# A change to a kernel

A Trainium2 kernel in raw Bass. Each change is traced through the code before it is run; then its result is given, and at the end why.

## The inputs

From the reference program:

~~~python
kernel_name = 'mk_seq_postln_d1_jaxref_r8_f21b35'
~~~

The reference program's inputs, by name, type and shape:

~~~text
L0_attn_x: float32 [8, 512, 128]
L0_attn_Wq: float32 [128, 128]
L0_attn_bq: float32 [128]
L0_attn_Wk: float32 [128, 128]
L0_attn_bk: float32 [128]
L0_attn_Wv: float32 [128, 128]
L0_attn_bv: float32 [128]
L0_attn_Wo: float32 [128, 128]
L0_attn_bo: float32 [128]
L0_ffn_wf: float32 [128, 128]
L0_ffn_uf: float32 [128, 128]
L0_ffn_bf: float32 [128]
L0_ffn_wi: float32 [128, 128]
L0_ffn_ui: float32 [128, 128]
L0_ffn_bi: float32 [128]
L0_ffn_wc: float32 [128, 128]
L0_ffn_uc: float32 [128, 128]
L0_ffn_bc: float32 [128]
L0_ffn_wo: float32 [128, 128]
L0_ffn_uo: float32 [128, 128]
L0_ffn_bo: float32 [128]
L0_ffn_in_c: float32 [128]
~~~

## The kernel

This version passes the check below. Parts that the changes do not touch are left out, as marked.

~~~python
from contextlib import ExitStack
import concourse.bass as bass
from concourse import mybir
ALU = mybir.AluOpType
ACT = mybir.ActivationFunctionType
F32 = mybir.dt.float32
F32R = mybir.dt.float32r
T = 8
N = 512
D = 128
C = N // D
DZ = D + 1
H = C // 2
STEPS = [(0, 0, C), (1, 0, C), (2, 0, C), (3, 0, C), (4, 0, H), (5, 0, H), (4, H, C), (6, 0, H),
         (7, 0, H), (5, H, C), (6, H, C), (7, H, C)]
FULL_PERIODS = 6
UNITS = [(0, 2, 0), (2, 2, 0), (4, 2, 0), (6, 2, 0), (0, 2, H), (2, 2, H), (4, 2, H), (6, 1, H), (7, 1, H)]
DVE_NORM = [1, 1, 2, 2, 2, 3, 0, 2, 2]
IN_PSUM = (6, 7, 8)
SHARED_LN = (0, 6)
BIAS_BY_PE = 4
FIRST_SPLIT = 5
VAR_BY_POOL = (0, 1, 2)
DIRECT = (0, 4)
PRELOADED = (5, 6, 7, 8)
LN_EPS = 1e-5
Z_EPS = 1e-6
WK_T, WQ_T = range(2)
WV, WO_T = range(2)
GATES = 3
BQ, BF, BI, BC, C0, BV = range(6)
COLS = 6
BK_ROW, BOUT_ROW = range(2)
HIGH, LOW, ONE = 0, 32, 64
WARM_UP = 8
def build(nc, x, xt, w_kq, w_vo_in, w_gate, w_out, rows, att_row, out):
    with ExitStack() as ctx:
        def sb(name, shape, dt=F32):
            return ctx.enter_context(nc.sbuf_tensor(name, shape, dt))
        def bank(name):
            return ctx.enter_context(nc.psum_tensor(name, [D, N], F32))
        def sem(name):
            return ctx.enter_context(nc.semaphore(name))
        x_rows = sb("x_rows", [D, T, C, D])
        x_cols = sb("x_cols", [D, T, C, D])
        wkq = sb("wkq", [D, 2 * D + COLS])
        wvo_in = sb("wvo_in", [D, 2, D])
        wgate = sb("wgate", [D, 2 * GATES, D])
        wout = sb("wout", [D, 2, D])
        col = wkq[:, 2 * D:]
        row = sb("row", [LOW + 1, 2, D])
        batt = sb("batt", [D, D])
        bk_wide = sb("bk_wide", [D, D])
        ident = sb("ident", [D, D])
        ones_r = sb("ones_r", [D, D], F32R)
        minus_half = sb("minus_half", [D, C])
        minus_one = sb("minus_one", [D, 1])
        half_b = sb("half_b", [D, 2])
        s0 = sb("s0", [D, 1])
        first_b = sb("first_b", [D, GATES])
        wgate_hi = sb("wgate_hi", [D, 2 * GATES, D], F32R)
        wgate_lo = sb("wgate_lo", [D, 2 * GATES, D], F32R)
        uo_half = sb("uo_half", [D, D])
        bv_wide = sb("bv_wide", [D, D])
        w_vo = sb("w_vo", [D, D])
        bias_z = sb("bias_z", [D, DZ])
        eps_z = sb("eps_z", [D, DZ])
        row_hi = sb("row_hi", [LOW + 1, 2, D], F32R)
        row_parts = sb("row_parts", [D, 2, D], F32R)
        table = sb("table", [D, 1])
        ident_r = sb("ident_r", [D, D], F32R)
        g_hi = sb("g_hi", [D, H * D], F32R)
        g_lo = sb("g_lo", [D, H * D], F32R)
        k_exp = sb("k_exp", [D, 2, C, D])
        k_rows = sb("k_rows", [D, 2, C, D])
        wq_hi = sb("wq_hi", [D, D], F32R)
        wq_lo = sb("wq_lo", [D, D], F32R)
        x_hi = sb("x_hi", [D, N], F32R)
        x_lo = sb("x_lo", [D, N], F32R)
        q_exp = sb("q_exp", [D, 2, N])
# ... lines 81 to 105 left out
        ps_f, ps_i, ps_c = bank("ps_f"), bank("ps_i"), bank("ps_c")
        ps_x1 = bank("ps_x1")
        ps_ctx = ctx.enter_context(nc.psum_tensor("ps_ctx", [D, 2, N], F32))
# ... lines 109 to 129 left out
        y_small_ok = sem("y_small_ok")
        st_ok, var_ok, rstd_ok, x1_ok = sem("st_ok"), sem("var_ok"), sem("rstd_ok"), sem("x1_ok")
        var2_ok, shift_ok = sem("var2_ok"), sem("shift_ok")
        minus_mean1_ok, shift1_ok, x1_act_ok = sem("minus_mean1_ok"), sem("shift1_ok"), sem("x1_act_ok")
        x1t_mm, x1c_ok, x1hi_ok, x1lo_ok = sem("x1t_mm"), sem("x1c_ok"), sem("x1hi_ok"), sem("x1lo_ok")
        f_mm, i_mm, c_mm = sem("f_mm"), sem("i_mm"), sem("c_mm")
        f_ok, i_ok, c_ok = sem("f_ok"), sem("i_ok"), sem("c_ok")
        keep_ok, new_ok, s_ok = sem("keep_ok"), sem("new_ok"), sem("s_ok")
        shi_ok = [sem(f"shi_ok{k}") for k in range(len(STEPS))]
        slo_ok = [sem(f"slo_ok{k}") for k in range(len(STEPS))]
        psum_w_mm = sem("psum_w_mm")
        out_mm, h_ok, w_ok, y2_ok, stored = sem("out_mm"), sem("h_ok"), sem("w_ok"), sem("y2_ok"), sem("stored")
        y2_act_ok = sem("y2_act_ok")
        g_pre_ok = sem("g_pre_ok")
        ident_r_ok, g_mm, g_hi_ok, g_lo_ok = sem("ident_r_ok"), sem("g_mm"), sem("g_hi_ok"), sem("g_lo_ok")
        block = ctx.enter_context(nc.Block())
        def small(a):
            return ps_k[:, 0:DZ] if a == T - 1 else ps_ctx[:, 1, 2 * DZ:3 * DZ]
        def ctx_of(b, half):
            if b < T - 1:
                return ctx_view[:, half]
            tile = ps_q[:, 0:2 * DZ] if half else ps_k[:, DZ:3 * DZ]
            return tile.rearrange("p (c d) -> p c d", d=DZ)
        def second_half(k):
            return STEPS[k][1] == H
        def before_in_bank(k):
            return max((j for j in range(k) if second_half(j) == second_half(k)), default=None)
        def dve_chunks(b):
            return range(H) if b in SHARED_LN else range(C)
        def x1_done(b, c):
            return sum(len(dve_chunks(j)) for j in range(b)) + c + 1
        def x1_low_done(t, c1):
            return t + 2 if t == T - 1 and c1 == C else t + 1
        def mean_of(n, c):
            return stats[:, n, c, 1:2]
        def rows_of(dram, t):
            return dram[t].rearrange("(p c) d -> p c d", c=C)
        def columns(k):
            _, c0, c1 = STEPS[k]
            return slice(c0 * D, c1 * D)
        def step_before(k):
            t, c0, _ = STEPS[k]
            return max(j for j in range(k) if STEPS[j][0] == t - 1 and STEPS[j][1] <= c0 < STEPS[j][2])
        def state(t):
            return s[:, t % 2].rearrange("p c d -> p (c d)")
        def blocks(u):
            t0, nt, c0 = UNITS[u]
            return [(t, c) for t in range(t0, t0 + nt) for c in (c0, c0 + 1)]
        def part_of(tile, u, t_first=0):
            t0, nt, c0 = UNITS[u]
            return tile[:, t_first + t0:t_first + t0 + nt, c0:c0 + H]
        def periods():
            for n in range(FULL_PERIODS):
                yield n + 1, n, n - 1 if n >= 1 else None, n - 2 if n >= 2 else None
        def sum_of(u):
            nt = UNITS[u][1]
            if u in IN_PSUM:
                return unit_bank[u][:, 0:nt * H * D].rearrange("p (t c d) -> p t c d", c=H, d=D)
            return part_of(x1, u)
        def act_norms(units):
            return sum(len(blocks(u)) - DVE_NORM[u] for u in range(units))
        @block.sync
        def _(sp):
            sp.dma_start(x_cols[:, 0], xt[0]).then_inc(x_cols_in[0], 16)
            sp.dma_start(row[:], rows.partition_broadcast(LOW + 1)).then_inc(row_in, 16)
            sp.dma_start(x_rows[:, 0], rows_of(x, 0)).then_inc(x_rows_in[0], 16)
            for t in range(1, T):
                sp.dma_start(x_cols[:, t], xt[t]).then_inc(x_cols_in[t], 16)
                sp.dma_start(x_rows[:, t], rows_of(x, t)).then_inc(x_rows_in[t], 16)
                if t == 1:
                    sp.dma_start(wgate[:], w_gate).then_inc(gate_in, 16)
                    sp.dma_start(bk_wide[:], rows[BK_ROW].partition_broadcast(D)).then_inc(bk_in, 16)
                if t == 3:
                    sp.dma_start(wout[:], w_out).then_inc(out_in, 16)
            for u, (t0, nt, c0) in enumerate(UNITS):
                sp.wait_ge(y2_ok, sum(DVE_NORM[:u + 1]))
                sp.wait_ge(y2_act_ok, act_norms(u + 1))
                sp.dma_start(out[t0:t0 + nt].rearrange("t (p c) d -> p t c d", c=C)[:, :, c0:c0 + H],
                             part_of(x1, u)).then_inc(stored, 16)
            sp.wait_ge(stored, 16 * len(UNITS))
        @block.gpsimd
        def _(pool):
            nc.gpsimd.memset(minus_one[:], -1.0).then_inc(minus_one_ok, 1)
            nc.gpsimd.memset(ident[:], 0.0).then_inc(pool_c, 1)
            nc.gpsimd.memset(minus_half[:], -0.5).then_inc(pool_c, 1)
            pool.wait_ge(pool_c, 2)
            nc.gpsimd.affine_select(out=ident[:], in_=ident[:], compare_op=ALU.not_equal, fill=1.0, base=0,
                                    pattern=[[-1, D]], channel_multiplier=1).then_inc(ident_ok, 1)
            def key_sums(a):
                pool.wait_ge(k_ok, a + 1)
                if a >= 1:
                    pool.wait_ge(k_sum_ok, a)
                nc.gpsimd.tensor_tensor(k_pair[:], k_rows[:, a % 2, 0:C // 2], k_rows[:, a % 2, C // 2:C],
                                        ALU.add).then_inc(k_pair_ok, 1)
                pool.wait_ge(k_pair_ok, a + 1)
                if a >= 2:
                    pool.wait_ge(kvo_mm, a - 1)
                nc.gpsimd.tensor_tensor(k_sum[:, a % 2], k_pair[:, 0], k_pair[:, 1], ALU.add).then_inc(k_sum_ok, 1)
            def reciprocal_root(b):
                pool.wait_ge(var_ok, b + 1)
                nc.gpsimd.tensor_tensor(rstd[:, b], var_eps[:, b], minus_half[:], ALU.pow).then_inc(rstd_ok, 1)
            def first_shift(b):
                pool.wait_ge(minus_mean1_ok, SHARED_LN.index(b) + 1)
                pool.wait_ge(rstd_ok, b + 1)
                nc.gpsimd.tensor_tensor(shift[:, b, H:C], minus_mean[:, b, H:C], rstd[:, b, H:C],
                                        ALU.mult).then_inc(shift1_ok, 1)
            def key_bias():
                pool.wait_ge(bk_in, 16)
                nc.gpsimd.tensor_scalar(bk_wide[:], bk_wide[:], 1.0, None, ALU.add).then_inc(bk_ok, 1)
            def second_variance(u):
                t0, nt, c0 = UNITS[u]
                pool.wait_ge(st_ok, T + u + 1)
                nc.gpsimd.tensor_scalar(part_of(var_eps, u, T), stats[:, T + t0:T + t0 + nt, c0:c0 + H, 2], 1.0 / D,
                                        LN_EPS, ALU.mult, ALU.add).then_inc(var2_ok, 1)
            def second_root(u):
                if u in VAR_BY_POOL:
                    pool.wait_ge(var2_ok, u + 1)
                else:
                    pool.wait_ge(var_ok, T + u - len(VAR_BY_POOL) + 1)
                nt = UNITS[u][1]
                nc.gpsimd.tensor_tensor(part_of(rstd, u, T), part_of(var_eps, u, T),
                                        minus_half[:, 0:nt * H].rearrange("p (t c) -> p t c", c=H),
                                        ALU.pow).then_inc(rstd_ok, 1)
            def state_low(k):
                pool.wait_ge(shi_ok[k], 1)
                t, part = STEPS[k][0], columns(k)
                nc.gpsimd.tensor_tensor(s_lo[:, t % 2, part], state(t)[:, part], s_hi[:, t % 2, part].bitcast(F32),
                                        ALU.subtract).then_inc(slo_ok[k], 1)
            def halve_weights():
                pool.wait_ge(gate_in, 16)
                nc.gpsimd.tensor_scalar(wgate[:, GATES:], wgate[:, GATES:], 0.5, None, ALU.mult).then_inc(halved_ok, 1)
            def halve_out_weight():
                pool.wait_ge(out_in, 16)
                nc.gpsimd.tensor_scalar(uo_half[:], wout[:, 1], 0.5, None, ALU.mult).then_inc(uo_ok, 1)
            key_sums(0)
            for k, a, b, t in periods():
                if t is not None and t >= 1:
                    pool.wait_ge(s_ok, t)
                    key_sums(a)
                    state_low(t - 1)
                if b is not None:
                    reciprocal_root(b)
                    if b in SHARED_LN:
# ... lines 273 to 288 left out
            halve_out_weight()
            for u in range(len(UNITS)):
                if u in VAR_BY_POOL:
                    second_variance(u)
                second_root(u)
        @block.tensor
        def _(pe):
            def warm_up():
                pe.wait_ge(ones_ok, 1)
                for _ in range(WARM_UP):
                    nc.tensor.matmul(ps_f[:], ones_r[:], ones_r[:].unsqueeze(1).to_broadcast([D, C, D]),
                                     start=True, stop=True)
            def keys(a):
# ... lines 302 to 313 left out
                if a >= BIAS_BY_PE:
                    mm.then_inc(k_mm, 1)
                    return
                if a == 0:
                    pe.wait_ge(rows_ok, 1)
                nc.tensor.matmul(ps_k[:], ones_r[:], row_parts[:, BK_ROW].unsqueeze(1).to_broadcast([D, C, D]),
                                 start=False, stop=True, skip_group_check=True).then_inc(k_mm, 1)
            def queries(a):
                if a >= 1:
                    pe.wait_ge(q_relu_ok, a)
                if a >= FIRST_SPLIT:
# ... lines 325 to 330 left out
                    nc.tensor.matmul(ps_q[:], wq_hi[:], x_lo[:], start=False, stop=True,
                                     skip_group_check=True).then_inc(q_mm, 1)
                    return
                nc.tensor.matmul(ps_q[:], wkq[:, WQ_T * D:(WQ_T + 1) * D], x_cols[:, a].rearrange("p c d -> p (c d)"),
                                 start=True, stop=True).then_inc(q_mm, 1)
            def keys_x(a):
                pe.wait_ge(x_rows_in[a], 16)
                pe.wait_ge(k_ok, a + 1)
                if 1 <= a < T - 1:
                    pe.wait_ge(y_small_ok, a)
                for c in range(C):
                    mm = nc.tensor.matmul(small(a)[:, 0:D], x_rows[:, a, c], k_rows[:, a % 2, c],
                                          start=(c == 0), stop=(c == C - 1))
                mm.then_inc(xk_mm, 1)
            def key_values(a):
                if a == 0:
                    pe.wait_ge(bias_z_ok, 1)
                    pe.wait_ge(w_vo_ok, 1)
                pe.wait_ge(k_sum_ok, a + 1)
                pe.wait_ge(xk_ok, a + 1)
                nc.tensor.matmul(small(a), k_sum[:, a % 2], bias_z[:], start=True, stop=False, skip_group_check=True)
                nc.tensor.matmul(small(a)[:, 0:D], xk[:, a % 2], w_vo[:], start=False, stop=True,
                                 skip_group_check=True).then_inc(kvo_mm, 1)
            def context(b):
                pe.wait_ge(q_ok, b + 1)
                pe.wait_ge(kvo_ok, b + 1)
                if 1 <= b < T - 1:
                    pe.wait_ge(y_ok, b)
                for c in range(C):
                    mm = nc.tensor.matmul(ctx_of(b, c // 2)[:, c % 2], q_cols[:, b % 2, c], kvo[:, b % 2],
                                          start=True, stop=True, skip_group_check=True)
                mm.then_inc(ctx_mm, 1)
            def x1_turned(b):
                if b == 0:
                    pe.wait_ge(ident_ok, 1)
                if b >= 1:
                    pe.wait_ge(x1c_ok, b)
                for c in range(C):
                    if c in dve_chunks(b):
                        pe.wait_ge(x1_ok, x1_done(b, c))
                    else:
                        pe.wait_ge(x1_act_ok, SHARED_LN.index(b) * H + c - H + 1)
                    mm = nc.tensor.transpose(ps_x1[:, c * D:(c + 1) * D], x1[:, b, c], ident[:])
                mm.then_inc(x1t_mm, 1)
            gates = [(f_ok, f_mm), (i_ok, i_mm), (c_ok, c_mm)]
            def gate_x_high(g, k):
                ps, used = gate_bank[second_half(k)][g], gates[g][0]
                t, part = STEPS[k][0], columns(k)
                if k == 0:
                    pe.wait_ge(split_lo, 1)
                elif before_in_bank(k) is not None:
                    pe.wait_ge(used, before_in_bank(k) + 1)
                elif g == 0:
                    pe.wait_ge(y_ok, T - 1)
                elif g == 1:
                    pe.wait_ge(y_small_ok, T - 1)
                else:
                    pe.wait_ge(y_ok, T)
                pe.wait_ge(x1hi_ok, t + 1)
# ... lines 390 to 393 left out
            def gate_x_low(g, k):
                ps, done = gate_bank[second_half(k)][g], gates[g][1]
                t, part = STEPS[k][0], columns(k)
                pe.wait_ge(x1lo_ok, x1_low_done(t, STEPS[k][2]))
                mm = nc.tensor.matmul(ps[:, part], wgate_hi[:, g], x1_lo[:, t, part], start=False, stop=(t == 0),
                                      skip_group_check=True)
                if t == 0:
                    mm.then_inc(done, 1)
            def gates_x(k):
                for g in range(GATES):
                    gate_x_high(g, k)
                for g in range(GATES):
                    gate_x_low(g, k)
# ... lines 407 to 419 left out
            def gates_x_high(k):
                for g in range(GATES):
                    gate_x_high(g, k)
            def gates_x_low(k):
                for g in range(GATES):
                    gate_x_low(g, k)
            def gates_s(k):
                for g in range(GATES):
                    gate_s(g, k)
            def out_x(u):
                ps = unit_bank[u]
                first_done = STEPS.index((T - 1, 0, H)) + 1
                if u == 0:
                    pe.wait_ge(out_in, 16)
                    pe.wait_ge(y_small_ok, T)
                if u == 1:
                    pe.wait_ge(f_ok, first_done)
                if u == 2:
                    pe.wait_ge(c_ok, first_done)
                if u == 4:
                    pe.wait_ge(w_ok, 1)
                pe.wait_ge(x1c_ok, T if u >= 3 else UNITS[u][0] + UNITS[u][1])
                if u in PRELOADED:
                    pe.wait_ge(g_pre_ok, PRELOADED.index(u) + 1)
                for j, (t, c) in enumerate(blocks(u)):
                    mm = nc.tensor.matmul(ps[:, j * D:(j + 1) * D], x1_cols[:, t, c], wout[:, 0],
                                          start=(j == 0 and u not in PRELOADED), stop=(u in PRELOADED),
                                          skip_group_check=True)
                if u in PRELOADED:
                    mm.then_inc(out_mm, 1)
                    return
                if u == 0 or u not in DIRECT:
                    return
                out_bias(u)
            def out_bias(u):
                ps, n = unit_bank[u], len(blocks(u))
                nc.tensor.matmul(ps[:, 0:n * D], ones_r[:], row_parts[:, BOUT_ROW].unsqueeze(1).to_broadcast([D, n, D]),
                                 start=False, stop=False, skip_group_check=True)
            def out_s(u):
                ps = unit_bank[u]
                if u == 0:
                    pe.wait_ge(uo_ok, 1)
                pe.wait_ge(s_ok, len(STEPS) if UNITS[u][2] else STEPS.index((T - 1, 0, H)) + 1)
                n = len(blocks(u))
                for j, (_, c) in enumerate(blocks(u)):
                    mm = nc.tensor.matmul(ps[:, j * D:(j + 1) * D], s[:, (T - 1) % 2, c], uo_half[:],
                                          start=False, stop=(j == n - 1), skip_group_check=True)
                mm.then_inc(out_mm, 1)
            def out_g(h):
                ps = g_bank[h]
                if h == 0:
                    pe.wait_ge(i_ok, STEPS.index((T - 1, 0, H)) + 1)
                else:
                    pe.wait_ge(g_lo_ok, 1)
                pe.wait_ge(uo_ok, 1)
                pe.wait_ge(s_ok, len(STEPS) if h else STEPS.index((T - 1, 0, H)) + 1)
                for j in range(H):
                    nc.tensor.matmul(ps[:, j * D:(j + 1) * D], s[:, (T - 1) % 2, h * H + j], uo_half[:],
# ... lines 478 to 480 left out
            def add_g(u):
                ps, nt = unit_bank[u], UNITS[u][1]
                if u == 1:
                    pe.wait_ge(ident_r_ok, 1)
                pe.wait_ge(g_hi_ok, 1)
                nc.tensor.matmul(ps[:, 0:nt * H * D], ident_r[:], g_hi[:].unsqueeze(1).to_broadcast([D, nt, H * D]),
                                 start=False, stop=False, skip_group_check=True)
                pe.wait_ge(g_lo_ok, 1)
                nc.tensor.matmul(ps[:, 0:nt * H * D], ident_r[:], g_lo[:].unsqueeze(1).to_broadcast([D, nt, H * D]),
                                 start=False, stop=True, skip_group_check=True).then_inc(out_mm, 1)
            def add_x1(u):
                t0, nt, c0 = UNITS[u]
                ps = unit_bank[u]
                pe.wait_ge(h_ok, u + 1)
                for j in range(nt):
                    mm = nc.tensor.matmul(ps[:, j * H * D:(j + 1) * H * D], ident[:],
                                          x1[:, t0 + j, c0:c0 + H].rearrange("p c d -> p (c d)"),
                                          start=False, stop=True, skip_group_check=True)
                mm.then_inc(psum_w_mm, 1)
            def setup_attention():
                pe.wait_ge(vo_in, 16)
                nc.tensor.matmul(ps_i[:, 0:D], wvo_in[:, WV], wvo_in[:, WO_T], start=True, stop=True,
                                 skip_group_check=True).then_inc(setup_mm, 1)
                pe.wait_ge(vecs_ok, 1)
                nc.tensor.matmul(ps_x1[:, 0:D], bv_wide[:], wvo_in[:, WO_T], start=True, stop=True,
                                 skip_group_check=True).then_inc(setup_mm, 1)
            def setup_gates():
                pe.wait_ge(halved_ok, 1)
                pe.wait_ge(s0_ok, 1)
                for g in range(GATES):
                    mm = nc.tensor.matmul(ps_c[:, g:g + 1], wgate[:, GATES + g], s0[:],
                                          start=True, stop=True, skip_group_check=True)
                mm.then_inc(setup_mm, 1)
# ... lines 514 to 517 left out
            for k, a, b, t in periods():
# ... lines 519 to 531 left out
                if t == 0:
# ... lines 533 to 539 left out
                    gate_x_low(2, t)
                    context(a)
                    continue
                if t is not None:
                    gates_x(t)
                    keys_x(a)
                    gate_s(0, t)
                key_values(a)
                if a == 1:
                    setup_gates()
                if t is not None:
                    gate_s(1, t)
                    gate_s(2, t)
                context(a)
                if b >= 2:
                    x1_turned(b)
            keys(7)
            queries(7)
            gates_x(4)
            keys_x(6)
            gate_s(0, 4)
            key_values(6)
            keys_x(7)
            gate_s(1, 4)
            gate_s(2, 4)
            context(6)
            key_values(7)
            x1_turned(5)
            context(7)
            gates_x(5)
            gates_s(5)
            gates_x(6)
            gates_s(6)
            x1_turned(6)
            out_x(0)
            gates_x(7)
            gates_s(7)
            x1_turned(7)
            gates_x(9)
            gates_x_high(8)
            out_bias(0)
            gates_x_low(8)
            gates_s(8)
            gates_s(9)
            out_x(1)
            out_s(0)
            out_g(0)
            gates_x(10)
            gates_s(10)
            add_g(1)
            out_x(2)
            add_g(2)
            gates_x(11)
            gates_s(11)
            out_x(3)
            add_g(3)
            out_x(4)
            out_g(1)
            out_s(4)
            out_x(5)
            out_x(6)
            out_x(7)
            out_x(8)
            add_x1(6)
            add_x1(7)
            add_x1(8)
        @block.scalar
        def _(act):
            act.dma_start(wkq[:], w_kq).then_inc(kq_in, 16)
            act.dma_start(wvo_in[:], w_vo_in).then_inc(vo_in, 16)
            act.dma_start(batt[:], att_row.partition_broadcast(D)).then_inc(batt_in, 16)
            act.wait_ge(minus_one_ok, 1)
            nc.scalar.activation(table[:], minus_one[:], ACT.Exp)
            def key_exp(a):
                act.wait_ge(k_mm, a + 1)
                nc.scalar.activation(k_exp[:, a % 2].rearrange("p c d -> p (c d)"), ps_k[:], ACT.Exp,
                                     bias=minus_one[:, 0:1]).then_inc(k_exp_ok, 1)
            def query_exp(a):
                act.wait_ge(q_mm, a + 1)
                nc.scalar.activation(q_exp[:, a % 2], ps_q[:], ACT.Exp, bias=col[:, BQ:BQ + 1]).then_inc(q_exp_ok, 1)
                nc.scalar.activation(q_relu[:, a % 2], ps_q[:], ACT.Relu, bias=col[:, BQ:BQ + 1]).then_inc(q_relu_ok, 1)
            def tanh(g, done, k, made, out_tile, scale, bias, ok):
                ps, part = gate_bank[second_half(k)][g], columns(k)
                act.wait_ge(done, k + 1)
                if k >= 1:
                    act.wait_ge(made, step_before(k) + 1)
                nc.scalar.activation(out_tile[:, part], ps[:, part], ACT.Tanh, bias=bias, scale=scale).then_inc(ok, 1)
            def forget_tanh(k):
                tanh(0, f_mm, k, keep_ok, th_f, 0.5, half_b[:, 0:1] if k else first_b[:, 0:1], f_ok)
            def input_tanh(k):
                tanh(1, i_mm, k, new_ok, th_i, 0.5, half_b[:, 1:2] if k else first_b[:, 1:2], i_ok)
                tanh(2, c_mm, k, new_ok, th_c, 1.0, col[:, BC:BC + 1] if k else first_b[:, 2:3], c_ok)
            def gates_tanh(k):
                forget_tanh(k)
                input_tanh(k)
            def state_high(k):
                act.wait_ge(s_ok, k + 1)
                t, part = STEPS[k][0], columns(k)
                nc.scalar.activation(s_hi[:, t % 2, part], state(t)[:, part], ACT.Copy).then_inc(shi_ok[k], 1)
            def g_high():
                act.wait_ge(g_mm, 1)
                nc.scalar.activation(g_hi[:], g_bank[0], ACT.Copy).then_inc(g_hi_ok, 1)
            def preload(u):
                nt = UNITS[u][1]
                act.wait_ge(g_mm, 2)
                if u == 5:
                    act.wait_ge(w_ok, 2)
                if u == 6:
                    act.wait_ge(w_ok, 3)
                nc.scalar.activation(unit_bank[u][:, 0:nt * H * D].rearrange("p (t m) -> p t m", t=nt),
                                     g_bank[1].unsqueeze(1).to_broadcast([D, nt, H * D]),
                                     ACT.Copy).then_inc(g_pre_ok, 1)
            def out_tanh(u):
                ps, n = unit_bank[u], len(blocks(u)) * D
                act.wait_ge(out_mm, u + 1)
                nc.scalar.activation(ps[:, 0:n], ps[:, 0:n], ACT.Tanh).then_inc(h_ok, 1)
            def normalise(u):
                act.wait_ge(shift_ok, u + 1)
                for t, c in blocks(u)[DVE_NORM[u]:]:
                    nc.scalar.activation(x1[:, t, c], sum_of(u)[:, t - UNITS[u][0], c - UNITS[u][2]], ACT.Identity,
                                         bias=shift[:, t, c:c + 1], scale=rstd[:, T + t, c:c + 1]).then_inc(y2_act_ok, 1)
            def first_normalise(b):
                act.wait_ge(shift1_ok, SHARED_LN.index(b) + 1)
                for c in range(H, C):
                    nc.scalar.activation(x1[:, b, c], x1[:, b, c], ACT.Identity, bias=shift[:, b, c:c + 1],
                                         scale=rstd[:, b, c:c + 1]).then_inc(x1_act_ok, 1)
            def key_bias(a):
                if a == BIAS_BY_PE:
                    act.wait_ge(bk_ok, 1)
                act.wait_ge(k_ok, a)
                nc.scalar.activation(ps_k[:].rearrange("p (c d) -> p c d", d=D),
                                     bk_wide[:].unsqueeze(1).to_broadcast([D, C, D]), ACT.Copy).then_inc(k_bias_ok, 1)
            def x_high(a):
                act.wait_ge(x_cols_in[a], 16)
                if a > FIRST_SPLIT:
                    act.wait_ge(q_mm, a)
                    act.wait_ge(x_lo_ok, a - FIRST_SPLIT)
                nc.scalar.activation(x_hi[:], x_cols[:, a].rearrange("p c d -> p (c d)"),
                                     ACT.Copy).then_inc(x_hi_ok, 1)
            def xk_copy(a):
                act.wait_ge(xk_mm, a + 1)
                nc.scalar.activation(xk[:, a % 2], small(a)[:, 0:D], ACT.Copy).then_inc(xk_ok, 1)
            def x1_high(b):
                act.wait_ge(x1t_mm, b + 1)
                nc.scalar.activation(x1_hi[:, b], ps_x1[:], ACT.Copy).then_inc(x1hi_ok, 1)
            def x1_whole(b):
                act.wait_ge(x1lo_ok, x1_low_done(b, C))
                nc.scalar.activation(x1_cols[:, b].rearrange("p c d -> p (c d)"), ps_x1[:],
                                     ACT.Copy).then_inc(x1c_ok, 1)
            act.wait_ge(kq_in, 16)
            key_exp(0)
            query_exp(0)
            act.wait_ge(setup_mm, 1)
            nc.scalar.activation(w_vo[:], ps_i[:, 0:D], ACT.Copy).then_inc(w_vo_ok, 1)
            act.wait_ge(ident_ok, 1)
            nc.scalar.activation(ident_r[:], ident[:], ACT.Copy).then_inc(ident_r_ok, 1)
            nc.scalar.activation(wq_hi[:], wkq[:, WQ_T * D:(WQ_T + 1) * D], ACT.Copy).then_inc(wq_hi_ok, 1)
            for k, a, b, t in periods():
                if a == 0:
                    xk_copy(a)
                key_exp(k)
                if a == 1:
                    xk_copy(a)
                    act.wait_ge(halved_ok, 1)
                    nc.scalar.activation(wgate_hi[:, GATES:2 * GATES], wgate[:, GATES:2 * GATES],
                                         ACT.Copy).then_inc(split_hi, 1)
                if t is not None and t >= 1:
                    state_high(t - 1)
                if t is not None:
                    x1_whole(t)
                if a == 2:
                    xk_copy(a)
                query_exp(k)
                if b == 0:
                    first_normalise(b)
                if a == 0:
                    act.wait_ge(gate_in, 16)
                    nc.scalar.activation(wgate_hi[:, 0:GATES], wgate[:, 0:GATES], ACT.Copy).then_inc(split_hi, 1)
                if k + 1 >= FIRST_SPLIT:
                    x_high(k + 1)
                if a > 2:
                    xk_copy(a)
                if t is not None:
                    forget_tanh(t)
                    key_bias(k + 1)
                    input_tanh(t)
                if b is not None:
                    x1_high(b)
            key_exp(7)
            state_high(3)
            x1_whole(4)
            query_exp(7)
            xk_copy(6)
            forget_tanh(4)
            xk_copy(7)
            input_tanh(4)
            x1_high(5)
            state_high(4)
            x1_whole(5)
            gates_tanh(5)
            first_normalise(6)
            x1_high(6)
            state_high(5)
            gates_tanh(6)
            x1_whole(6)
            gates_tanh(7)
            x1_high(7)
            state_high(7)
            state_high(6)
            gates_tanh(8)
            x1_whole(7)
            gates_tanh(9)
            out_tanh(0)
            state_high(9)
            g_high()
            gates_tanh(10)
            out_tanh(1)
            state_high(10)
            out_tanh(2)
            normalise(0)
            gates_tanh(11)
            out_tanh(3)
            normalise(1)
            preload(5)
            out_tanh(4)
            preload(6)
            out_tanh(5)
            preload(7)
            preload(8)
            out_tanh(6)
            normalise(2)
            out_tanh(7)
            out_tanh(8)
            normalise(3)
            normalise(4)
            normalise(5)
            normalise(6)
        @block.vector
        def _(dve):
            def setup():
                nc.vector.memset(ones_r[:].bitcast(F32), 1.0).then_inc(ones_ok, 1)
                nc.vector.memset(row_parts[:].bitcast(F32), 0.0).then_inc(dve_c, 1)
                nc.vector.memset(bias_z[:], 1.0).then_inc(dve_c, 1)
                nc.vector.memset(eps_z[:], Z_EPS).then_inc(dve_c, 1)
                dve.wait_ge(dve_c, 3)
                nc.vector.memset(row_parts[ONE:ONE + 1, BK_ROW].bitcast(F32), 1.0).then_inc(dve_c, 1)
                dve.wait_ge(dve_c, 4)
                dve.wait_ge(row_in, 16)
                nc.vector.tensor_copy(row_hi[LOW:LOW + 1], row[LOW:LOW + 1]).then_inc(dve_c, 1)
                nc.vector.tensor_copy(row_parts[HIGH:HIGH + 1], row[HIGH:HIGH + 1]).then_inc(dve_c, 1)
                dve.wait_ge(dve_c, 6)
                nc.vector.tensor_tensor(row_parts[LOW:LOW + 1], row[LOW:LOW + 1], row_hi[LOW:LOW + 1].bitcast(F32),
                                        ALU.subtract).then_inc(rows_ok, 1)
                dve.wait_ge(kq_in, 16)
                dve.wait_ge(ones_ok, 1)
                nc.vector.tensor_scalar(bv_wide[:], ones_r[:].bitcast(F32), col[:, BV:BV + 1], None,
                                        ALU.mult).then_inc(vecs_ok, 1)
                nc.vector.tensor_scalar(half_b[:], col[:, BF:BI + 1], 0.5, None, ALU.mult).then_inc(dve_c, 1)
                nc.vector.tensor_scalar(s0[:], col[:, C0:C0 + 1], 2.0, None, ALU.mult).then_inc(s0_ok, 1)
            def setup_products():
                dve.wait_ge(batt_in, 16)
                nc.vector.tensor_scalar(eps_z[:, 0:D], batt[:], Z_EPS, None, ALU.mult).then_inc(eps_z_ok, 1)
                dve.wait_ge(setup_mm, 2)
                nc.vector.tensor_tensor(bias_z[:, 0:D], ps_x1[:, 0:D], batt[:], ALU.add).then_inc(bias_z_ok, 1)
            def first_biases():
                dve.wait_ge(setup_mm, 3)
                nc.vector.tensor_tensor(first_b[:], ps_c[:, 0:GATES], col[:, BF:BC + 1], ALU.add).then_inc(first_b_ok, 1)
                dve.wait_ge(first_b_ok, 1)
                nc.vector.tensor_scalar(first_b[:, 0:2], first_b[:, 0:2], 0.5, None, ALU.mult).then_inc(first_b_ok, 1)
            def split_low():
                dve.wait_ge(split_hi, 1)
                nc.vector.tensor_tensor(wgate_lo[:, 0:GATES], wgate[:, 0:GATES], wgate_hi[:, 0:GATES].bitcast(F32),
                                        ALU.subtract).then_inc(split_lo, 1)
            def split_state_low():
                dve.wait_ge(split_hi, 2)
                nc.vector.tensor_tensor(wgate_lo[:, GATES:], wgate[:, GATES:], wgate_hi[:, GATES:].bitcast(F32),
                                        ALU.subtract).then_inc(split_s_lo, 1)
            def statistics(b):
                for c in range(0, C, 2):
                    st = nc.vector.bn_stats(stats[:, b, c:c + 2].rearrange("p c m -> p (c m)"),
                                            x1[:, b, c:c + 2].rearrange("p c d -> p d c"))
                st.then_inc(st_ok, 1)
            def variance(b):
                dve.wait_ge(st_ok, b + 1)
                nc.vector.tensor_scalar(var_eps[:, b], stats[:, b, :, 2], 1.0 / D, LN_EPS, ALU.mult,
                                        ALU.add).then_inc(var_ok, 1)
                if b in SHARED_LN:
                    nc.vector.tensor_scalar(minus_mean[:, b, H:C], stats[:, b, H:C, 1], -1.0, None,
                                            ALU.mult).then_inc(minus_mean1_ok, 1)
            def normalise(b):
                dve.wait_ge(rstd_ok, b + 1)
                for c in dve_chunks(b):
                    nc.vector.tensor_scalar(x1[:, b, c], x1[:, b, c], mean_of(b, c), rstd[:, b, c:c + 1],
                                            ALU.subtract, ALU.mult).then_inc(x1_ok, 1)
            def reciprocal_z(b):
                dve.wait_ge(ctx_mm, b + 1)
                if b < T - 1:
                    nc.vector.reciprocal(z_inv[:, b % 2].rearrange("p (b c) -> p b c", c=2),
                                         ctx_view[:, :, :, D]).then_inc(z_ok, 1)
                    return
                for half in range(2):
                    nc.vector.reciprocal(z_inv[:, b % 2, half * H:half * H + H], ctx_of(b, half)[:, :, D]).then_inc(z_ok, 1)
            def residual(b, chunks, done):
                dve.wait_ge(z_ok, b + 1 if b < T - 1 else T + 1)
                for c in chunks:
                    ins = nc.vector.scalar_tensor_tensor(x1[:, b, c], ctx_of(b, c // 2)[:, c % 2, 0:D],
                                                         z_inv[:, b % 2, c:c + 1], x_rows[:, b, c, 0:D], ALU.mult, ALU.add)
                ins.then_inc(done, 1)
            def x1_low(b, c0=0, c1=C):
                dve.wait_ge(x1hi_ok, b + 1)
                part = slice(c0 * D, c1 * D)
                nc.vector.tensor_tensor(x1_lo[:, b, part], ps_x1[:, part], x1_hi[:, b, part].bitcast(F32),
                                        ALU.subtract).then_inc(x1lo_ok, 1)
            def key_max(a):
                dve.wait_ge(k_exp_ok, a + 1)
                nc.vector.scalar_tensor_tensor(k_rows[:, a % 2], k_exp[:, a % 2], 1.0,
                                               ps_k[:].rearrange("p (c d) -> p c d", d=D), ALU.min,
                                               ALU.max).then_inc(k_ok, 1)
            def kept_state(k):
                t, part = STEPS[k][0], columns(k)
                dve.wait_ge(f_ok, k + 1)
                if t == 0:
                    nc.vector.tensor_scalar(keep[:], th_f[:], 1.0, s0[:, 0:1], ALU.add, ALU.mult).then_inc(keep_ok, 1)
                else:
                    nc.vector.scalar_tensor_tensor(keep[:, part], th_f[:, part], 1.0, state(t - 1)[:, part],
                                                   ALU.add, ALU.mult).then_inc(keep_ok, 1)
            def new_state(k):
                part = columns(k)
                dve.wait_ge(i_ok, k + 1)
                dve.wait_ge(c_ok, k + 1)
                nc.vector.scalar_tensor_tensor(new[:, part], th_i[:, part], 1.0, th_c[:, part],
                                               ALU.add, ALU.mult).then_inc(new_ok, 1)
            def next_state(k):
                t, part = STEPS[k][0], columns(k)
                dve.wait_ge(keep_ok, k + 1)
                dve.wait_ge(new_ok, k + 1)
                nc.vector.scalar_tensor_tensor(state(t)[:, part], keep[:, part], 0.5, new[:, part],
                                               ALU.mult, ALU.add).then_inc(s_ok, 1)
            def step(k):
                kept_state(k)
                new_state(k)
                next_state(k)
            def state_low(k):
                dve.wait_ge(shi_ok[k], 1)
                t, part = STEPS[k][0], columns(k)
                nc.vector.tensor_tensor(s_lo[:, t % 2, part], state(t)[:, part], s_hi[:, t % 2, part].bitcast(F32),
                                        ALU.subtract).then_inc(slo_ok[k], 1)
            def attention_end(b):
                residual(b, range(H, C), y_small_ok)
                residual(b, range(H), y_ok)
                dve.wait_ge(y_ok, b + 1)
                dve.wait_ge(y_small_ok, b + 1)
                statistics(b)
                variance(b)
            def x_low(a):
                dve.wait_ge(x_hi_ok, a - FIRST_SPLIT + 1)
                if a > FIRST_SPLIT:
                    dve.wait_ge(q_mm, a)
                nc.vector.tensor_tensor(x_lo[:], x_cols[:, a].rearrange("p c d -> p (c d)"), x_hi[:].bitcast(F32),
                                        ALU.subtract).then_inc(x_lo_ok, 1)
            def query_sum(a):
                dve.wait_ge(q_exp_ok, a + 1)
                dve.wait_ge(q_relu_ok, a + 1)
                nc.vector.scalar_tensor_tensor(q_cols[:, a % 2].rearrange("p c d -> p (c d)"), q_exp[:, a % 2], 1.0,
                                               q_relu[:, a % 2], ALU.min, ALU.add).then_inc(q_ok, 1)
            def key_values(a):
                if a == 0:
                    dve.wait_ge(eps_z_ok, 1)
                dve.wait_ge(kvo_mm, a + 1)
                nc.vector.tensor_tensor(kvo[:, a % 2], small(a), eps_z[:], ALU.add).then_inc(kvo_ok, 1)
# ... lines 910 to 916 left out
            for k, a, b, t in periods():
# ... lines 918 to 923 left out
                if b == 1:
# ... lines 925 to 930 left out
                    variance(b)
                else:
                    attention_end(b)
                if a == 1:
# ... lines 935 to 943 left out
                if a > 2:
                    key_values(a)
                normalise(b)
                if a == 1:
                    split_low()
                    first_biases()
                    query_sum(k)
                if t is not None:
                    kept_state(t)
                    new_state(t)
# ... lines 954 to 959 left out
            query_sum(7)
            key_values(6)
            normalise(5)
            kept_state(4)
            new_state(4)
            reciprocal_z(6)
            key_values(7)
            next_state(4)
            residual(6, range(H, C), y_small_ok)
            x1_low(5)
            residual(6, range(H), y_ok)
            dve.wait_ge(y_ok, 7)
            dve.wait_ge(y_small_ok, 7)
            statistics(6)
            variance(6)
            reciprocal_z(7)
            residual(7, range(H), y_ok)
            residual(7, range(H, C), y_small_ok)
            normalise(6)
            dve.wait_ge(y_ok, 8)
            dve.wait_ge(y_small_ok, 8)
            statistics(7)
            variance(7)
            step(5)
            x1_low(6)
            state_low(5)
            normalise(7)
            step(6)
            step(7)
            x1_low(7, 0, H)
            state_low(7)
            x1_low(7, H, C)
            def g_low():
                dve.wait_ge(g_hi_ok, 1)
                nc.vector.tensor_tensor(g_lo[:], g_bank[0], g_hi[:].bitcast(F32), ALU.subtract).then_inc(g_lo_ok, 1)
            def second_residual(u):
                t0, nt, c0 = UNITS[u]
                dve.wait_ge(h_ok, u + 1)
                nc.vector.tensor_tensor(part_of(x1, u), part_of(x1, u),
                                        unit_bank[u][:, 0:nt * H * D].rearrange("p (t c d) -> p t c d", c=H, d=D),
                                        ALU.add).then_inc(w_ok, 1)
            def second_statistics(u):
                t0, nt, c0 = UNITS[u]
                if u in IN_PSUM:
                    dve.wait_ge(psum_w_mm, IN_PSUM.index(u) + 1)
                else:
                    dve.wait_ge(w_ok, u + 1)
                for t in range(t0, t0 + nt):
                    st = nc.vector.bn_stats(stats[:, T + t, c0:c0 + H].rearrange("p c m -> p (c m)"),
                                            sum_of(u)[:, t - t0].rearrange("p c d -> p d c"))
                st.then_inc(st_ok, 1)
            def second_variance(u):
                t0, nt, c0 = UNITS[u]
                dve.wait_ge(st_ok, T + u + 1)
                nc.vector.tensor_scalar(part_of(var_eps, u, T), stats[:, T + t0:T + t0 + nt, c0:c0 + H, 2], 1.0 / D,
                                        LN_EPS, ALU.mult, ALU.add).then_inc(var_ok, 1)
            def second_shift(u):
                t0, nt, c0 = UNITS[u]
                dve.wait_ge(rstd_ok, T + u + 1)
                nc.vector.scalar_tensor_tensor(part_of(shift, u), stats[:, T + t0:T + t0 + nt, c0:c0 + H, 1], -1.0,
                                               part_of(rstd, u, T), ALU.mult, ALU.mult).then_inc(shift_ok, 1)
            def second_normalise(u):
                dve.wait_ge(rstd_ok, T + u + 1)
                for t, c in blocks(u)[:DVE_NORM[u]]:
                    nc.vector.tensor_scalar(x1[:, t, c], sum_of(u)[:, t - UNITS[u][0], c - UNITS[u][2]], mean_of(T + t, c),
                                            rstd[:, T + t, c:c + 1], ALU.subtract, ALU.mult).then_inc(y2_ok, 1)
            step(8)
            step(9)
            second_residual(0)
            state_low(9)
            g_low()
            second_statistics(0)
            step(10)
            second_residual(1)
            state_low(10)
            second_shift(0)
            second_statistics(1)
            second_residual(2)
            second_normalise(0)
            step(11)
            second_shift(1)
            second_statistics(2)
            second_normalise(1)
            second_residual(3)
            second_statistics(3)
            second_variance(3)
            second_shift(2)
            second_normalise(2)
            second_residual(4)
            second_statistics(4)
            second_variance(4)
            second_shift(3)
            second_normalise(3)
            for u in range(5, len(UNITS)):
                if u not in IN_PSUM:
                    second_residual(u)
                second_statistics(u)
                second_variance(u)
                if DVE_NORM[u - 1] < len(blocks(u - 1)):
                    second_shift(u - 1)
                second_normalise(u - 1)
            second_normalise(len(UNITS) - 1)
def kernel(**inputs):
    import numpy as np
    import concourse.bacc as bacc
    from concourse.bass_utils import run_bass_kernel_spmd
    i = {name.removeprefix("L0_"): np.asarray(a) for name, a in inputs.items()}
    x = np.ascontiguousarray(i["attn_x"])
    xt = np.ascontiguousarray(x.reshape(T, D, C, D).transpose(0, 3, 2, 1))
    def packed(*mats):
        return np.ascontiguousarray(np.stack(mats, axis=1))
    cols = packed(i["attn_bq"], i["ffn_bf"], i["ffn_bi"], i["ffn_bc"], i["ffn_in_c"], i["attn_bv"])
    arrays = {
        "x": x,
        "xt": xt,
        "w_kq": np.ascontiguousarray(np.concatenate([i["attn_Wk"].T, i["attn_Wq"].T, cols], axis=1)),
        "w_vo_in": packed(i["attn_Wv"], i["attn_Wo"].T),
        "w_gate": packed(*(i["ffn_" + n].T for n in ("wf", "wi", "wc", "uf", "ui", "uc"))),
        "w_out": packed(i["ffn_wo"].T, i["ffn_uo"].T),
        "rows": np.ascontiguousarray(np.stack([i["attn_bk"], i["ffn_bo"]])),
        "att_row": i["attn_bo"],
    }
    nc = bacc.Bacc("TRN2", target_bir_lowering=False, num_devices=1)
    aps = [nc.dram_tensor(n, a.shape, F32, kind="ExternalInput").ap() for n, a in arrays.items()]
    out = nc.dram_tensor("out", (T, N, D), F32, kind="ExternalOutput").ap()
    build(nc, *aps, out)
    return run_bass_kernel_spmd(nc, [arrays], core_ids=[0]).results[0]["out"]
~~~

## The check

Each version is built for the chip and then run in the instruction-level simulator with its race detector on. The run must end, and the outputs must be finite and agree with the reference within bounds. A version can fail by a data race, a semaphore race, a deadlock, NaN or inf, wrong values, a read of memory that it has not written, or a refusal by the build. The simulator fills memory that was never written with NaN and refuses most reads of bytes that still belong to an earlier tile.

## Change 1, to the kernel above

~~~diff
--- before.py
+++ after.py
@@ -15,8 +15,8 @@
          (7, 0, H), (5, H, C), (6, H, C), (7, H, C)]
 FULL_PERIODS = 6
 UNITS = [(0, 2, 0), (2, 2, 0), (4, 2, 0), (6, 2, 0), (0, 2, H), (2, 2, H), (4, 2, H), (6, 1, H), (7, 1, H)]
-DVE_NORM = [1, 1, 2, 2, 2, 3, 0, 2, 2]
-IN_PSUM = (6, 7, 8)
+DVE_NORM = [1, 1, 2, 2, 2, 2, 0, 2, 2]
+IN_PSUM = (5, 6, 7, 8)
 SHARED_LN = (0, 6)
 BIAS_BY_PE = 4
 FIRST_SPLIT = 5
@@ -598,6 +598,7 @@
             out_s(4)
             out_x(5)
             out_x(6)
+            add_x1(5)
             out_x(7)
             out_x(8)
             add_x1(6)
@@ -1050,15 +1051,21 @@
             second_variance(4)
             second_shift(3)
             second_normalise(3)
-            for u in range(5, len(UNITS)):
-                if u not in IN_PSUM:
-                    second_residual(u)
-                second_statistics(u)
-                second_variance(u)
-                if DVE_NORM[u - 1] < len(blocks(u - 1)):
-                    second_shift(u - 1)
-                second_normalise(u - 1)
-            second_normalise(len(UNITS) - 1)
+            second_statistics(5)
+            second_variance(5)
+            second_shift(4)
+            second_normalise(4)
+            second_statistics(6)
+            second_variance(6)
+            second_shift(5)
+            second_statistics(7)
+            second_variance(7)
+            second_statistics(8)
+            second_variance(8)
+            second_shift(6)
+            second_normalise(5)
+            second_normalise(7)
+            second_normalise(8)
 def kernel(**inputs):
     import numpy as np
     import concourse.bacc as bacc
~~~

### Trace

1. Hunks.
- Hunk 1: `DVE_NORM[5]` goes from 3 to 2, and unit 5 joins `IN_PSUM`. This touches `sum_of`, `act_norms`, the wait values on `psum_w_mm`, `y2_ok` and `y2_act_ok`, and `unit_bank[5]`.
- Hunk 2: `add_x1(5)` is added on PE between `out_x(6)` and `out_x(7)`. It waits on `h_ok`, writes `unit_bank[5]`, reads `x1[:, 2:4, 2:4]` and increments `psum_w_mm`.
- Hunk 3: the DVE tail loop is unrolled and reordered. `second_residual(5)` is gone with its `w_ok` increment. `second_normalise(6)`, an empty loop with one wait on `rstd_ok`, is gone. `second_normalise(5)` moves behind the statistics of units 6, 7 and 8.

2. Counts of the store semaphores. Blocks per unit are 4 for units 0 to 6 and 2 for units 7 and 8. `DVE_NORM` running sums are 1, 2, 4, 6, 8, 10, 10, 12, 14. DVE normalises in the order 0, 1, 2, 3, 4, 5, 7, 8 with 1, 1, 2, 2, 2, 2, 2, 2 increments, so `y2_ok` reaches 10 after unit 5, 12 after unit 7 and 14 after unit 8. ACT shares are 3, 3, 2, 2, 2, 2, 4, 0, 0, with running sums 3, 6, 8, 10, 12, 14, 18, 18, 18. `normalise(0)` to `normalise(6)` give these 18. Both counts match the waits of `sp`.

3. `w_ok` after the removal. The increments left come from `second_residual(0)` to `(4)`, five in all. The printed waits are 1 in `out_x(4)`, 2 and 3 in `preload`, and `u + 1` up to 5 in `second_statistics(4)`. Unit 5 now takes the branch `if u in IN_PSUM`, so the wait for 6 disappears. All printed waits can be met.

4. `psum_w_mm`. PE increments in the order `add_x1(5)`, `(6)`, `(7)`, `(8)`. `IN_PSUM.index(u) + 1` gives 1, 2, 3, 4 for the same units. Each value names the right unit. `shift_ok` gets increments for units 0 to 6 in order, and ACT `normalise(u)` waits for `u + 1` up to 7. `var_ok` and `rstd_ok` keep the order 5, 6, 7, 8, which Pool's `second_root` expects.

5. Can PE block at `add_x1(5)`? It waits on `pe.wait_ge(h_ok, u + 1)`, which is 6, from `out_tanh(5)`. The ACT order is `preload(5)`, `out_tanh(4)`, `preload(6)`, `out_tanh(5)`, `preload(7)`, `preload(8)`, `out_tanh(6)`. `out_tanh(5)` needs `out_mm` at 6 from `out_x(5)`, issued before the new call. `preload(6)` needs `w_ok` at 3, given early on DVE. `out_x(7)` and `out_x(8)` need `g_pre_ok` at 3 and 4, which ACT gives after `out_tanh(5)` without waiting on later PE work. `out_tanh(7)` and `(8)` come after `normalise(2)`, which needs `shift_ok` at 3 from `second_shift(2)`, ahead of the changed tail. DVE `second_statistics(8)` needs `add_x1(8)`, so `h_ok` at 9 from `out_tanh(8)`, which precedes `normalise(3)` on ACT. No cycle forms.

6. Does `add_x1(5)` add or overwrite? It uses `start=False` on `ps[:, j*256:(j+1)*256]` for j = 0, 1, columns 0 to 511. The Trainium skill, "PSUM — Partial Sum Buffer", states that a matmul without `first_mm` adds where the bit is set, that any matmul write sets the bit on its columns, and that ScalarE writes leave the bits alone. `out_x(5)` writes four blocks of 128 columns with `start=(j == 0 and u not in PRELOADED)`, false for unit 5, so all 512 columns have the bit set afterwards. A clear needs a start matmul in that bank between `out_x(5)` and `add_x1(5)`. Only `out_x(6)` lies between, and it is also preloaded with no start. The sum is tanh plus `x1`, equal to the removed residual. The operands `ident` and `x1` are both fp32 in SBUF, with 256 output columns, within one bank.

7. Who writes what `add_x1(5)` reads? `x1[:, 2:4, 2:4]` was written by the first `normalise(2)` and `(3)` on DVE, and `x1_turned` waited on `x1_ok` for those chunks earlier on PE. The PSUM contents come from `out_tanh(5)`, ordered by `h_ok` at 6. Later writes to that part of `x1` are `second_normalise(5)` and ACT `normalise(5)`, both behind `psum_w_mm` at 1 through `second_statistics(5)`, `st_ok`, `var_ok` and `rstd_ok`. The write after read is ordered.

8. Does the longer life of `unit_bank[5]` meet another unit? The definition of `unit_bank` is left out. `preload(7)` and `preload(8)` follow `out_tanh(5)` on ACT with no wait on `w_ok` at 6, so in the printed code they never depended on the removed residual to free a bank. Nothing printed shows an overlap.

9. New readers of `unit_bank[5]`. `sum_of(5)` now returns the PSUM bank. DVE `second_normalise(5)` reads `blocks(5)[:2]`, (2,2) and (2,3), columns 0 to 255. ACT `normalise(5)` reads `blocks(5)[2:]`, (3,2) and (3,3), columns 256 to 511 of the same bank on all 128 partitions. Before the change both read `part_of(x1, 5)` in SBUF, and no PSUM unit was split: unit 6 had `DVE_NORM` 0, ACT only, and units 7 and 8 had 2 of 2 blocks, DVE only. Unit 5 is the first with two engines reading one bank.

10. Is anything ordering those two readers? ACT `normalise(5)` waits only on `act.wait_ge(shift_ok, u + 1)`, value 6, from `second_shift(5)`. On DVE `second_normalise(5)` comes later and waits only on `dve.wait_ge(rstd_ok, T + u + 1)`, value 14, from Pool. The waits between them on DVE are `psum_w_mm` at 3 and 4, `st_ok`, and `rstd_ok` at 15. The latest ACT point they imply is `out_tanh(8)`, through `h_ok` at 9, which precedes `normalise(3)`, `(4)` and `(5)` on ACT. DVE never waits on `y2_act_ok`, and ACT never waits on `y2_ok`. Neither read is ordered after the other. The same page of the Trainium skill states that ScalarE and VectorE reads of one bank and quadrant collide even at disjoint columns, raise `PSUM_COLLISION` and return wrong data. The reordering makes an overlap in time less likely but gives no edge.

11. Remaining readers. ACT `normalise(6)` on unit 6's bank follows `second_statistics(6)` through `shift_ok` at 7. `second_statistics(5)` precedes ACT `normalise(5)` through `shift_ok` at 6. Both pairs are ordered by semaphores.

12. Weighing. Counts, accumulation and wait cycles close. The one fault is the unordered pair of step 10, whose missing edge exists on every schedule. It should be reported as a PSUM bank conflict between ACT `normalise(5)` and DVE `second_normalise(5)`. A pass remains possible if the detector flags two reads only when they overlap in time. The forecast is a data race.

Verdict before the run: it fails with a data race (chance of passing: 27 in 100).

### Result

The version failed with a data race.

~~~text
PsumBankConflict: PSUM bank conflict (core 0): DVE READ(ps_f) and the earlier Activation READ(ps_f) both use PSUM bank 2, partitions 0-31, and nothing orders them: the earlier instruction is Activation instruction #142 and engine DVE is only synchronized with Activation instructions through #136.
Prior Instruction I-1334 : ACT Activation out=[dt.float32@x1_set+1920:[[4096, 128], [1, 128]]] in=[dt.float32@ps_f_set+384:[[512, 128], [1, 128]], dt.float32@shift_set+15:[[32, 128], [1, 1]], dt.float32@rstd_set+47:[[64, 128], [1, 1]], 0] func=ActivationFunctionType.Identity  update:S[y2_act_ok]++1
Current Instruction I-1788 : DVE TensorScalarPtr wait:S[rstd_ok]>=14 out=[dt.float32@x1_set+1280:[[4096, 128], [1, 128]]] in=[dt.float32@ps_f_set:[[512, 128], [1, 128]], dt.float32@stats_set+127:[[192, 128], [1, 1]], dt.float32@rstd_set+42:[[64, 128], [1, 1]]] op0=AluOpType.subtract reverse0=False op1=AluOpType.mult reverse1=False apply_transpose=False is_tensor_scalar_addr=False is_scalar_tensor_tensor=False is_tensor_tensor_scan=False negate_second_output=False  update:S[y2_ok]++1
~~~

## Trying a fix

Step 10 found it: Activation #142 is the second block of `normalise(5)`, I-1788 the first of `second_normalise(5)`, both reading `ps_f`; DVE is synchronized only through #136. A repair that keeps the split in PSUM needs an edge, such as a DVE wait on `y2_act_ok`.

~~~diff
--- before.py
+++ after.py
@@ -1064,4 +1064,5 @@
             second_variance(8)
             second_shift(6)
+            dve.wait_ge(y2_act_ok, act_norms(6))
             second_normalise(5)
             second_normalise(7)
~~~

`act_norms(6)` is 14, the count after `normalise(5)`, so both ACT reads end before DVE reads. ACT needs `shift_ok` at 6, which DVE gives before the new wait, so no cycle forms. The four later increments of `normalise(6)` follow the counted ones on ACT, so the semaphore does not race. Units 7 and 8 are normalised by DVE alone. The left-out definition of `unit_bank` is the remaining risk. A pass is likely. Chance of passing: 92 in 100.

The patched version passed the check.

The run confirms that `act_norms(6)`, 14, supplies the missing edge from ACT `normalise(5)` to DVE `second_normalise(5)`; the patched version was not run on a chip. The patch cures the fault and keeps the whole change. It gives up the overlap of the two halves of unit 5, and `second_normalise(7)` and `(8)` queue behind the wait. Giving unit 5 to one engine through `DVE_NORM[5]` would be another place to mend and would not need that edge.

## Why change 1 failed

The rule comes from the Trainium skill, "PSUM — Partial Sum Buffer": two engines on one bank and quadrant at the same time collide, reads included, even at disjoint columns. The original kernel was safe because unit 5 was normalised from `x1` in SBUF and each PSUM unit had one normalising engine.

On a chip an overlap in time would raise `PSUM_COLLISION` and give wrong reads (not run).

The trace in hindsight. Steps 9 and 10 decided it: they named both readers of unit 5's bank and showed the missing edge. The counts recompute (`y2_ok` 10, 12, 14; `y2_act_ok` 18; `psum_w_mm` 1 to 4). The last sentence of step 9 is too wide: the bank of unit 6 was already read by two engines, DVE `second_statistics(6)` and ACT `normalise(6)`, in an order that step 11 shows; unit 5 is the first whose normalising reads are split between engines. Step 8 rested on the left-out definition of `unit_bank`; the message names unit 5's bank as `ps_f`. The message bears on the doubt of step 12: it argues from missing synchronisation between two reads of one bank and names no overlap in time. The patched version keeps `add_x1(5)`, which supports step 6 in the simulator only.

To carry over. When a change moves a buffer from SBUF into a PSUM bank, list every engine that reads or writes that bank. Work split between ScalarE and VectorE on disjoint columns of one bank and quadrant then needs an order between them, such as a semaphore wait, or a single engine.
